# A change to a kernel

A Trainium2 kernel in raw Bass for eight cores. Each change is traced through the code before it is run; then its result is given, and at the end why.

## The inputs

From the reference program:

~~~python
kernel_name = 'mk_vit_tower_postln_d1_tok_img768_r4_0d0924'
~~~

The reference program's inputs, by name, type and shape, before any split over the cores:

~~~text
x: float32 [64, 3, 96, 96]
L0_tok_w: float32 [192, 3, 16, 16]
L0_tok_b: float32 [192]
L0_attn_ln_w: float32 [192]
L0_attn_ln_b: float32 [192]
L0_attn_mf_in_w: float32 [768, 192]
L0_attn_mf_conv_w: float32 [384, 4]
L0_attn_mf_conv_b: float32 [384]
L0_attn_mf_xproj_w: float32 [44, 384]
L0_attn_mf_dt_w: float32 [384, 12]
L0_attn_mf_dt_b: float32 [384]
L0_attn_mf_A_log: float32 [384, 16]
L0_attn_mf_D: float32 [384]
L0_attn_mf_out_w: float32 [192, 384]
L0_attn_mb_in_w: float32 [768, 192]
L0_attn_mb_conv_w: float32 [384, 4]
L0_attn_mb_conv_b: float32 [384]
L0_attn_mb_xproj_w: float32 [44, 384]
L0_attn_mb_dt_w: float32 [384, 12]
L0_attn_mb_dt_b: float32 [384]
L0_attn_mb_A_log: float32 [384, 16]
L0_attn_mb_D: float32 [384]
L0_attn_mb_out_w: float32 [192, 384]
L0_attn_proj_w: float32 [192, 384]
L0_attn_proj_b: float32 [192]
L0_ffn_phi: float32 [192, 64, 1]
L0_ffn_scale: float32 [1]
L0_ffn_w1: float32 [64, 192, 768]
L0_ffn_b1: float32 [64, 768]
L0_ffn_w2: float32 [64, 768, 192]
L0_ffn_b2: float32 [64, 192]
~~~

## The kernel

This version passes the check below. Parts that the changes do not touch are left out, as marked.

~~~python
import concourse.bass as bass
from concourse import mybir
from contextlib import ExitStack
F32, BF16 = mybir.dt.float32, mybir.dt.bfloat16
ALU = mybir.AluOpType
ACT = mybir.ActivationFunctionType
AX = mybir.AxisListType
CORES = 8
ALL_IMAGES, COLORS, SIDE, PATCH = 64, 3, 96, 16
GRID = SIDE // PATCH
M = GRID * GRID
IMAGES = ALL_IMAGES // CORES
T = IMAGES * M
PIXELS = COLORS * PATCH * PATCH
KC = PIXELS // 128
PIECES = 5
PIECE = (CORES - 1) * T // (PIECES - 1)
REST_RING = 3
HALVES = 2
D = 192
DH = D // 2
DI = 2 * D
# ... lines 23 to 29 stand in the diff
XD = SPLIT + DR
BLK = 2 * M
NBLK = T // BLK
EXPERTS, HID = 64, 768
HC = HID // 128
PAIRS = EXPERTS // 2
FOURS = EXPERTS // 4
W1_COLS = 3 * HID
W2_COLS = 2 * HC * D
PAIR_COLS = W1_COLS + W2_COLS
EARLY, MIDDLE, LATE = 7, 1, 3
SLOTS = EARLY + MIDDLE + LATE
# ... lines 42 to 47 left out
BANK = 512
# ... lines 49 to 51 left out
class Tally:
    def __init__(self, sem):
        self.sem, self.n = sem, 0
    def add(self, instruction):
        instruction.then_inc(self.sem, 1)
        self.n += 1
        return self.n
    def settle(self, engine, instruction):
        engine.wait_ge(self.sem, self.add(instruction))
def allocate(nc, stack, buffers, shapes, dtype=F32):
    for name, shape in shapes.items():
        buffers[name] = stack.enter_context(nc.sbuf_tensor(name, shape, dtype))[:]
def semaphores(nc, stack, names):
    return [stack.enter_context(nc.semaphore(name)) for name in names.split()]
def bank(mem, k, cols=BANK, rows=128, off=0):
    return mem.psum[0:rows, k * BANK + off:k * BANK + off + cols]
def two_banks(mem, k, cols, rows=128):
# ... lines 69 to 75 left out
def row_stats(nc, mem, ve, rows_of, made=None, first=1):
    for i in range(NBLK):
        if made and i % 2 == 0:
            ve.wait_ge(made, first + i // 2)
        last = nc.vector.bn_stats(mem.stats[:, i, :], rows_of(i))
    return last
def layernorm_scale(nc, mem, ve, chain, var_ready):
    for i in range(NBLK):
        last = nc.vector.bn_aggr(mem.moments[:, i, :], mem.stats[:, i, :])
    chain.settle(ve, last)
    nc.vector.tensor_scalar(mem.rstd, mem.moments[:, :, 1], 1e-5, None, ALU.add).then_inc(var_ready, 1)
# ... lines 87 to 96 left out
def hold_clock(nc, mem, k, count):
    for _ in range(count):
        nc.tensor.transpose(bank(mem, k, 128), mem.ident, mem.ident)
def load_w1(engine, mem, w, pair, loaded):
    slot = pair % W1_SLOTS
    engine.dma_start(mem.w1_slots[slot], w["experts"][pair][:, 0:W1_COLS]).then_inc(loaded.w1[slot], 16)
def load_w2(engine, mem, w, pair, loaded):
    slot = pair % SLOTS
    engine.dma_start(mem.w2_slots[slot], w["experts"][pair][:, W1_COLS:]).then_inc(loaded.w2[slot], 16)
# ... lines 106 to 108 left out
def patch_stage(nc, mem, w, loaded):
    with ExitStack() as stack:
# ... lines 111 to 127 left out
        def chunk_cols(p, half=None):
            step = KC // HALVES
            return slice(0, KC * tokens(p)) if half is None else slice(half * step * tokens(p), (half + 1) * step * tokens(p))
        def high(p, half=None):
            return upper_halves(mem.x[p][:, chunk_cols(p, half)])
        def rest(p, half=None):
            return mem.x_rest[p % REST_RING][:, chunk_cols(p, half)]
        def middle(p, half=None):
            return upper_halves(rest(p, half))
        def low(p, half=None):
# ... lines 138 to 143 left out
        with nc.Block() as block:
            @block.sync
            def _(sp):
# ... lines 147 to 156 left out
            def _(pool):
# ... lines 158 to 171 left out
            def _(act):
# ... lines 173 to 193 left out
                for half in range(2):
                    act.wait_ge(cols_made, half + 1)
                    nc.scalar.activation(mem.hT[:, half, :], bank(mem, 2 + half, T, DH), ACT.Identity,
                                         bias=mem.ln_b[:, half:half + 1], scale=mem.ln_w[:, half:half + 1]).then_inc(cols_kept, 1)
                act.wait_ge(cols_kept, 2)
            @block.vector
            def _(ve):
                chain = Tally(chain_sem)
                def split(p):
                    ve.wait_ge(x_loaded[p], 16)
                    if p >= REST_RING:
                        ve.wait_ge(acc_made, p - REST_RING + 1)
                    for half in range(HALVES):
                        raw = mem.x[p][:, chunk_cols(p, half)]
                        nc.vector.tensor_tensor(rest(p, half), raw, high(p, half), ALU.subtract).then_inc(rest_made, 1)
                    for half in range(HALVES):
                        ve.wait_ge(rest_made, HALVES * p + half + 1)
                        nc.vector.tensor_tensor(low(p, half), rest(p, half), middle(p, half), ALU.subtract).then_inc(low_made, 1)
# ... lines 212 to 231 left out
                for half in range(2):
                    raw, peak, scale, inverse = mem.tok_raw[:, half], *(x[:, half:half + 1] for x in (mem.wq_max, mem.wq_scale, mem.wq_inv))
# ... lines 234 to 279 left out
            def _(pe):
# ... lines 281 to 302 left out
                nc.tensor.matmul(bank(mem, 4, NARROW, BLK, WIDE), mem.wq_scale[0:NARROW, 1:2].broadcast_to([NARROW, BLK]),
                                 mem.ident[0:NARROW, 0:NARROW], start=False, stop=True, skip_group_check=True).then_inc(ws_made, 1)
# ... lines 305 to 323 left out
                for p in range(PIECES):
# ... lines 325 to 329 left out
                    for kind, of in enumerate((high, middle, low)):
                        if kind == 1:
                            pe.wait_ge(rest_made, HALVES * (p + 1))
# ... lines 333 to 342 left out
                nc.tensor.transpose(bank(mem, 6, 128, 1), mem.one_max, mem.ident).then_inc(spread, 1)
# ... lines 344 to 355 left out
                for half in range(2):
                    for i in range(NBLK):
                        last = nc.tensor.transpose(bank(mem, 2 + half, BLK, DH, i * BLK), mem.hn[:, i, half * DH:(half + 1) * DH],
                                                   mem.ident[0:BLK, 0:BLK])
# ... lines 360 to 386 stand in the diff
            return tile.rearrange("p (c t) -> p c t", c=CH)
        def images(tile):
# ... lines 389 to 398 stand in the diff
            return mem.psum[:, IN_BANK * BANK:IN_BANK * BANK + W]
        with nc.Block() as block:
            @block.sync
# ... lines 402 to 422 stand in the diff
                            at = (2 * d + part) * 2 * DI + col
                            last = nc.tensor.matmul(out, mem.in_wT[:, at:at + 128], mem.hT[:, part, :], start=part == 0, stop=part == 1)
                    elif kind == "xd":
                        pe.wait_ge(silu_done, (d + 1) * CH)
                        for k in range(CH):
                            at = (d * CH + k) * XD
                            last = nc.tensor.matmul(out[0:XD], mem.xproj_wT[:, at:at + XD], chunk(mem.u[d], k), start=k == 0, stop=k == CH - 1)
                    else:
# ... lines 431 to 437 stand in the diff
                    if u >= 1:
                        pe.wait_ge(in_made, u)
                    nc.tensor.matmul(bank(mem, B_BANK, T), mem.pick[:, n:n + 1].broadcast_to([SPLIT, 128]), mem.split[d],
                                     start=True, stop=True).then_inc(b_made, 1)
                def spread_c(u):
                    d, n = divmod(u, NS)
                    if u >= 1:
                        pe.wait_ge(c_kept, u)
                    nc.tensor.matmul(bank(mem, C_BANK, T), mem.pick[:, NS + n:NS + n + 1].broadcast_to([SPLIT, 128]), mem.split[d],
                                     start=True, stop=True).then_inc(c_made, 1)
                def add_y(u):
                    d, n = divmod(u, NS)
                    if u < UNITS - 1:
                        pe.wait_ge(z_made, u + 1)
# ... lines 452 to 465 stand in the diff
                def out_product(d, c, i):
                    pe.wait_ge(gated, 2 * d + (1 if c == 0 else 2))
                    step = nc.tensor.matmul(out_psum(i), mem.gated[d][:, c * T + i * BLK:c * T + (i + 1) * BLK],
# ... lines 469 to 471 left out
                def first_output(k):
                    if k < NBLK:
                        residual(k)
                    elif k < (1 + CH) * NBLK:
# ... lines 476 to 502 stand in the diff
                for k in range(NS - 3, (1 + CH) * NBLK):
                    first_output(k)
                for i in range(NBLK):
                    out_product(1, 0, i)
                for i in range(NBLK):
                    for c in range(1, CH):
                        step = out_product(1, c, i)
                    if i % 2 == 1:
                        step.then_inc(out_made, 1)
            @block.scalar
            def _(act):
                def start_conv(d, c):
                    act.wait_ge(made, job("u", d, c) + 1)
# ... lines 516 to 562 stand in the diff
                    act.wait_ge(c_made, u + 1)
                    if u >= C_ROWS:
# ... lines 565 to 620 stand in the diff
            def _(ve):
                chain, tap = Tally(ve_chain), Tally(tap_chain)
                def taps(d):
                    tap_at = [0] * CH
                    for c, k in ((0, 1), (0, 2), (1, 1), (0, 3), (1, 2), (2, 1), (1, 3), (2, 2), (2, 3)):
                        if k == 1:
                            ve.wait_ge(conv_started, d * CH + c + 1)
# ... lines 628 to 632 left out
                        step = nc.vector.scalar_tensor_tensor(tile[:, :, now], raw[:, :, then], mem.conv_w[:, at:at + 1],
                                                              tile[:, :, now], ALU.mult, ALU.add)
                        if k < 3:
                            tap_at[c] = tap.add(step)
                        else:
# ... lines 638 to 668 stand in the diff
                        ve.wait_ge((dtu0_ready, dtu1_ready)[d], 1)
                    ve.wait_ge(b_made, u + 1)
                    if u >= 1:
                        ve.wait_ge(scanned, u)
                    row = bank(mem, B_BANK, T).unsqueeze(1).broadcast_to([128, CH, T])
                    nc.vector.tensor_tensor(chunks(in_psum()), chunks(mem.dtu[d]), row, ALU.mult).then_inc(in_made, 1)
                def scan(u):
                    ve.wait_ge(in_made, u + 1)
                    ve.wait_ge(decayed, u + 1)
                    if u >= FLOWS:
                        d, n = divmod(u - FLOWS, NS)
                        if n == NS - 1:
# ... lines 681 to 719 stand in the diff
                ve.wait_ge(scanned, UNITS)
                ve.wait_ge(c_kept, UNITS)
                for c in range(CH):
                    tile = chunk(mem.flow[(UNITS - 1) % FLOWS], c)
                    nc.vector.tensor_tensor(tile, tile, mem.c_row[(UNITS - 1) % C_ROWS], ALU.mult).then_inc(last_z_made, 1)
# ... lines 725 to 734 left out
        last = nc.vector.tensor_copy(mem.xs[:, pairs, 2 * e, e * IMAGES:(e + 1) * IMAGES].rearrange("p n (a i) -> p n a i", i=2), wide[:, e, pairs])
# ... lines 736 to 739 left out
        half = slice(e * 64, (e + 1) * 64)
        last = nc.scalar.activation(mem.xs[half, pairs, 1, e * IMAGES:(e + 1) * IMAGES].rearrange("p n (a i) -> p n a i", i=2),
                                    narrow[half, pairs], ACT.Copy)
    return last
def route_stage(nc, mem, w, loaded):
    with ExitStack() as stack:
        (chain_sem, var_ready, std_ready, normed, xn_ready, xn_turned, xn_kept, l_made, lc_made,
         tok_shift, tok_exp, slot_shift, slot_exp, d_ready, d_turned, d_masked, mask_made, c_ready, xs_made) = semaphores(
# ... lines 748 to 752 left out
        lc_psum = bank(mem, 5, NBLK * EXPERTS, BLK).rearrange("p (a n) -> p a n", a=NBLK)
        d_psum = bank(mem, 6, NBLK * EXPERTS, BLK).rearrange("p (a n) -> p a n", a=NBLK)
        c_psum = bank(mem, C_TURNED_BANK, T, EXPERTS)
# ... lines 756 to 761 stand in the diff
                sp.wait_ge(xs_made, 1)
                load_w2(sp, mem, w, SLOTS - 1, loaded)
            @block.gpsimd
            def _(pool):
# ... lines 766 to 776 left out
            def _(ve):
                chain = Tally(chain_sem)
# ... lines 779 to 782 left out
                for i in range(NBLK):
                    nc.vector.tensor_scalar(mem.xn[:, i, :], sums(mem, i), mem.moments[:, i, 0:1], mem.norm[:, i:i + 1],
                                            ALU.subtract, ALU.mult).then_inc(xn_ready, 1)
# ... lines 786 to 796 left out
                nc.vector.tensor_tensor(eT, lT, over_tokens, ALU.subtract).then_inc(tok_shift, 1)
                ve.wait_ge(lc_made, 1)
                chain.settle(ve, nc.vector.tensor_reduce(mem.slot_stat, lc_psum, AX.X, ALU.max))
                nc.vector.tensor_tensor(lc_psum, lc_psum, over_slots, ALU.subtract).then_inc(slot_shift, 1)
# ... lines 801 to 803 left out
                nc.vector.tensor_tensor(eT, eT, over_tokens, ALU.mult).then_inc(d_ready, 1)
# ... lines 805 to 809 left out
                for i in range(2):
                    nc.vector.tensor_scalar(mem.d_pair[:, :, :, i, :], d_psum.rearrange("p a (n e) -> p a e n", e=2), mem.mask[:, i:i + 1],
                                            None, ALU.mult).then_inc(d_masked, 1)
                nc.vector.tensor_tensor(mem.c_soft, lc_psum, over_slots, ALU.mult).then_inc(c_ready, 1)
# ... lines 814 to 816 left out
            def _(act):
# ... lines 818 to 820 left out
                for half in range(2):
                    act.wait_ge(xn_turned, half + 1)
                    nc.scalar.activation(mem.xnT[:, half, :], turn_psum[half], ACT.Copy).then_inc(xn_kept, 1)
# ... lines 824 to 831 left out
            def _(pe):
# ... lines 833 to 870 left out
def expert_stage(nc, mem, w, out, loaded):
    with ExitStack() as stack:
# ... lines 873 to 877 left out
        with nc.Block() as block:
            @block.sync
            def _(sp):
# ... lines 881 to 902 left out
            def _(pe):
# ... lines 904 to 967 left out
                def bias():
# ... lines 969 to 988 left out
            def _(act):
# ... lines 990 to 994 left out
                def keep_ys(g):
# ... lines 996 to 998 left out
                    nc.scalar.activation(mem.ys, bank(mem, DOWN_BANK, D), ACT.Copy).then_inc(ys_kept, 1)
                lay_narrow(nc, mem, slice(2, PAIRS)).then_inc(narrow_laid, 1)
                nc.scalar.activation(mem.cT, bank(mem, C_TURNED_BANK, T, EXPERTS), ACT.Copy).then_inc(c_kept, 1)
# ... lines 1002 to 1009 left out
            def _(ve):
                chain = Tally(chain_sem)
                lay_wide(nc, mem, slice(2, PAIRS)).then_inc(wide_laid, 1)
                for g in range(FOURS):
# ... lines 1014 to 1020 left out
                    for hh in range(2):
                        for a in range(2):
# ... lines 1023 to 1025 left out
                            nc.vector.tensor_tensor(dst.rearrange("p t (e b) -> p t e b", e=2), src.rearrange("p t (e b) -> p t e b", e=2),
                                                    b1.unsqueeze(3).broadcast_to([128, 3, 2, IMAGES]), ALU.add).then_inc(biased, 1)
# ... lines 1028 to 1030 left out
                    nc.vector.tensor_tensor(mem.share.rearrange("p (b t) -> p b t", t=M), bank(mem, SHARE_BANK, T).rearrange("p (b t) -> p b t", t=M),
                                            mem.owner.unsqueeze(2).broadcast_to([128, IMAGES, M]), ALU.mult).then_inc(share_kept, 1)
# ... lines 1033 to 1035 left out
def build(nc, w, out):
    buffers = {}
    with ExitStack() as stack:
        buffers["psum"] = stack.enter_context(nc.psum_tensor("psum", [128, 8 * BANK], F32))[:]
# ... lines 1040 to 1047 left out
        size = KC * PIECE
        buffers["x_rest"] = [early[:, k * size:(k + 1) * size] for k in range(REST_RING)]
        lows = early[:, REST_RING * size:REST_RING * size + X_COLS // 2].bitcast(BF16)
        buffers["x_low"] = [lows[:, 0:KC * T]] + [lows[:, KC * (T + p * PIECE):KC * (T + (p + 1) * PIECE)] for p in range(PIECES - 1)]
        assert REST_RING * size + X_COLS // 2 <= EARLY * PAIR_COLS - X_COLS
        slots = [early[:, s * PAIR_COLS:(s + 1) * PAIR_COLS] for s in range(EARLY)]
# ... lines 1054 to 1060 stand in the diff
        assert 3 * W >= W1_COLS
        allocate(nc, mixer, buffers, {
# ... lines 1063 to 1069 stand in the diff
                "tok_raw": [128, 2, PIXELS], "packout": [DH, sum(PACKOUT.values())], "ones": [128, 128], "tok_ab": [128, 2],
                "wq_max": [128, 2], "wq_scale": [128, 2], "wq_inv": [128, 2], "f_max": [128, 2, PIECES - 1], "f_min": [128, 2, PIECES - 1],
                "ends": [128, 2, 2], "one_max": [128, 1], "own_peak": [BLK, 1], "top_max": [1, 1], "q_scale": [BLK, 1], "q_inv": [BLK, 1],
                "ws_row": [BLK, D], "b_row": [BLK, D], "h": [BLK, NBLK, D], "hn": [BLK, NBLK, D], "proj_bias": [BLK, D],
                "phi_sq": [DH, 2 * EXPERTS], "phi_n2": [DH, EXPERTS], "phi_scale": [DH, 1]})
# ... lines 1075 to 1090 stand in the diff
        buffers["xnT"] = last[0:DH, cut:cut + 2 * T].rearrange("p (h t) -> p h t", h=2)
        buffers["eT"] = last[0:EXPERTS, cut + 2 * T:cut + 3 * T]
        assert cut + 3 * T <= W2_COLS
        rows = buffers["rows"][0:BLK]
# ... lines 1095 to 1102 stand in the diff
            "ys": [128, D], "share": [128, T]})
        at = 0
        for name, cols in (("up_out", HID // 2), ("biased", HC * 32), ("hidden", HC * 32)):
# ... lines 1106 to 1108 left out
        mem = type("Memory", (), buffers)
        loaded = type("Loaded", (), {part: semaphores(nc, stack, " ".join(f"loaded_{part}_{s}" for s in range(W1_SLOTS)))
# ... lines 1111 to 1123 left out
    def both(name, p, turn=False):
# ... lines 1125 to 1165 left out
~~~

## The check

Each version is built for the chip and then run in the instruction-level simulator with its race detector on. The run must end, and the outputs must be finite and agree with the reference within bounds. A version can fail by a data race, a semaphore race, a deadlock, NaN or inf, wrong values, a read of memory that it has not written, or a refusal by the build. The simulator fills memory that was never written with NaN and refuses most reads of bytes that still belong to an earlier tile. The race detector takes semaphore waits and drains, with what follows from them, as order. Queue order serves between TensorE's matmuls and transposes, except in the row-tile case below; on another engine it does not order a compute instruction's write after an earlier compute instruction's read, whatever the distance. It also counts as data races, when nothing orders them, two engines on one PSUM bank and 32-partition quadrant, reads included; two matmuls from different row tiles of one tiling mode into one bank and quadrant; and two Pool instructions in which different Q7 cores both read or both write the same 16 partitions, the cores being counted from each operand's start partition. A wait on an engine's compute instruction covers its earlier compute instructions. Most reads of SBUF or PSUM bytes last written under another tensor's name are refused, padding included.

## Change 1, to the kernel above

~~~diff
--- before.py
+++ after.py
@@ -23,7 +23,7 @@
 CH = DI // 128
 W = CH * T
 HALF = W // 2
-C_ROWS, FLOWS = 3, 3
+C_ROWS, DECAYS, FLOWS = 3, 3, 4
 NS, DR = 16, 12
 BC = 2 * NS
 SPLIT = 3 * BC
@@ -360,27 +360,30 @@
                     last.then_inc(cols_made, 1)
                 hold_clock(nc, mem, 7, 4)
 Y_BANK, B_BANK, C_BANK, IN_BANK = (0, 6), 2, 3, 4
-SKIP_UNITS = (8, 10, 12, 14)
-PRELUDE = ([("u", d, c) for d in range(2) for c in range(CH)] + [("z", 0, 0), ("z", 0, 1), ("xd", 0, 0), ("z", 0, 2)]
-           + [("dt", 0, c) for c in range(CH)] + [("z", 1, 0), ("xd", 1, 0), ("z", 1, 1), ("z", 1, 2)]
-           + [("dt", 1, c) for c in range(CH)])
-READERS = {("u", 0): "v", ("u", 1): "v", ("z", 0): "a", ("z", 1): "a", ("xd", 0): "v", ("xd", 1): "v", ("dt", 0): "av", ("dt", 1): "v"}
+PRELUDE = ([("u", d, c) for d in range(2) for c in range(CH)] + [("z", 0, 0), ("xd", 0, 0)] + [("dt", 0, c) for c in range(CH)])
+READERS = {"u": "v", "z": "a", "xd": "v", "dt": "av"}
+LAZY = ([("z", 0, 1), ("z", 0, 2), ("xd", 1, 0)] + [("dt", 1, c) for c in range(CH)] + [("z", 1, c) for c in range(CH)])
+LAZY_BANK = 6
+PE_LAZY = {3: (2,), 5: (3, 4), 6: (5,), 12: (6, 7), 13: (8,)}
+SKIP_UNITS = {8: (0, 0), 10: (0, 1), NS + 4: (1, 0), NS + 6: (1, 1)}
 def mixer_stage(nc, mem, w, loaded):
     with ExitStack() as stack:
-        (made, act_freed, ve_freed, conv_started, conv_done, tap_chain, silu_done, xd_kept, high_kept, split_ready, exp_done, err_done, less_error,
-         logged, sized, dt0_ready, dt1_ready, dtu0_ready, dtu1_ready, skip_ready, b_made, c_made, c_kept, decayed, in_made,
-         scanned, z_made, last_z_made, y_added, y_whole, zeroed, gated, out_made, ve_chain, rest_made) = semaphores(
+        (made, act_freed, ve_freed, lazy_made, lazy_freed, conv_started, conv_done, tap_chain, silu_done, xd_kept, high_kept, split_ready,
+         split_chain, exp_done, one_made, err_done, less_error, logged, sized, dt0_ready, dt1_ready, dtu0_ready, dtu1_ready, skip_ready,
+         b_made, c_made, c_kept, decayed, in_made, scanned, z_made, last_z_made, y_added, y_whole, zeroed, gate1_ready, gated, out_made,
+         ve_chain, rest_made) = semaphores(
             nc, stack, " ".join("m_" + x for x in (
-                "made act_freed ve_freed conv_started conv_done tap_chain silu xd_kept high_kept split_ready exp err less_error "
-                "logged sized dt0_ready dt1_ready dtu0_ready dtu1_ready skip b_made c_made c_kept decayed in_made "
-                "scanned z_made last_z y_added y_whole zeroed gated out_made ve_chain rest").split()))
+                "made act_freed ve_freed lazy_made lazy_freed conv_started conv_done tap_chain silu xd_kept high_kept split_ready "
+                "split_chain exp one_made err less_error logged sized dt0_ready dt1_ready dtu0_ready dtu1_ready skip "
+                "b_made c_made c_kept decayed in_made scanned z_made last_z y_added y_whole zeroed gate1 gated out_made "
+                "ve_chain rest").split()))
         UNITS = 2 * NS
         def job(*what):
             return PRELUDE.index(what)
         def job_bank(*what):
             return (job(*what) + 6) % 8
         def freed(j, engine):
-            return sum(engine in READERS[kind, d] for kind, d, _ in PRELUDE[:j + 1])
+            return sum(engine in READERS[kind] for kind, _, _ in PRELUDE[:j + 1])
         def chunk(tile, c):
             return tile[:, c * T:(c + 1) * T]
         def chunks(tile):
@@ -389,10 +392,13 @@
             return tile.rearrange("p (b t) -> p b t", t=M)
         def half(tile, a):
             return tile[:, a * HALF:(a + 1) * HALF]
-        def t_exp(d):
-            return mem.flow[2 * d]
-        def t_one(d):
-            return (mem.flow[1], mem.dtu[1])[d]
+        def lazy(*what):
+            return LAZY.index(what)
+        def lazy_bank(*what):
+            return bank(mem, LAZY_BANK + lazy(*what) % 2, T)
+        t_exp = (mem.flow[0], mem.gate[1])
+        t_one = (mem.flow[1], mem.dtu[1])
+        t_log = (mem.flow[2], mem.dtu[1])
         def out_psum(i):
             return bank(mem, i // 2, D, BLK, (i % 2) * D)
         def in_psum():
@@ -402,21 +408,15 @@
             def _(sp):
                 for pair in range(EARLY):
                     load_pair(sp, mem, w, pair, loaded)
-                sp.wait_ge(made, len(PRELUDE))
+                load_w1(sp, mem, w, SLOTS, loaded)
+                sp.wait_ge(lazy_made, len(LAZY))
                 for pair in range(EARLY, EARLY + MIDDLE):
                     load_pair(sp, mem, w, pair, loaded)
-                load_w1(sp, mem, w, SLOTS, loaded)
-                load_w2(sp, mem, w, EARLY + MIDDLE, loaded)
                 sp.wait_ge(gated, 2)
                 load_w1(sp, mem, w, EARLY + MIDDLE, loaded)
             @block.tensor
             def _(pe):
-                def project(j):
-                    kind, d, c = PRELUDE[j]
-                    if j >= 8:
-                        pe.wait_ge(act_freed, freed(j - 8, "a"))
-                        pe.wait_ge(ve_freed, freed(j - 8, "v"))
-                    out = bank(mem, job_bank(kind, d, c), T)
+                def product(out, kind, d, c):
                     if kind in "uz":
                         col = (c + (CH if kind == "z" else 0)) * 128
                         for part in range(2):
@@ -431,7 +431,16 @@
                         pe.wait_ge(xd_kept, d + 1)
                         last = nc.tensor.matmul(out, mem.dt_wT[SPLIT:XD, d * DI + c * 128:d * DI + (c + 1) * 128], mem.xd[d][SPLIT:XD],
                                                 start=True, stop=True)
-                    last.then_inc(made, 1)
+                    return last
+                def project(j):
+                    if j >= 8:
+                        pe.wait_ge(act_freed, freed(j - 8, "a"))
+                        pe.wait_ge(ve_freed, freed(j - 8, "v"))
+                    product(bank(mem, job_bank(*PRELUDE[j]), T), *PRELUDE[j]).then_inc(made, 1)
+                def project_lazy(k):
+                    if k >= 2:
+                        pe.wait_ge(lazy_freed, k - 1)
+                    product(lazy_bank(*LAZY[k]), *LAZY[k]).then_inc(lazy_made, 1)
                 def spread_b(u):
                     d, n = divmod(u, NS)
                     pe.wait_ge(split_ready, d + 1)
@@ -452,14 +461,14 @@
                     for a in range(2):
                         if u == UNITS - 1:
                             pe.wait_ge(last_z_made, CH - 1 + a)
-                        last = nc.tensor.matmul(bank(mem, Y_BANK[d] + a, HALF), mem.ident, half(mem.flow[u % FLOWS], a), start=u == 0, stop=n == NS - 1)
+                        last = nc.tensor.matmul(bank(mem, Y_BANK[d] + a, HALF), mem.ident, half(mem.flow[u % FLOWS], a), start=n == 0, stop=n == NS - 1)
                         if n == NS - 1:
                             last.then_inc(y_whole, 1)
                     if n < NS - 1:
                         last.then_inc(y_added, 1)
                 def add_skip(d, a):
                     pe.wait_ge(skip_ready, d * CH + CH - 1 + a)
-                    nc.tensor.matmul(bank(mem, Y_BANK[d] + a, HALF), mem.ident, half(mem.gated[d], a), start=d == 1, stop=False)
+                    nc.tensor.matmul(bank(mem, Y_BANK[d] + a, HALF), mem.ident, half(mem.gated[d], a), start=False, stop=False)
                 def residual(i):
                     pe.wait_ge(gated, 1)
                     nc.tensor.matmul(out_psum(i), mem.ident[0:BLK, 0:BLK], mem.h2[:, i, :], start=i % 2 == 0, stop=False, skip_group_check=True)
@@ -476,27 +485,27 @@
                         out_product(0, *divmod(k - NBLK, NBLK))
                 for j in range(len(PRELUDE)):
                     project(j)
-                pe.wait_ge(act_freed, freed(job("z", 1, CH - 1), "a"))
-                hold_clock(nc, mem, job_bank("z", 1, CH - 1), 40)
-                pe.wait_ge(act_freed, freed(job("z", 1, 1), "a"))
-                pe.wait_ge(ve_freed, freed(job("z", 1, 1), "v"))
+                for c in range(2):
+                    pe.wait_ge(act_freed, freed(job("dt", 0, c), "a"))
+                    pe.wait_ge(ve_freed, freed(job("dt", 0, c), "v"))
+                    project_lazy(c)
                 spread_b(0)
                 spread_c(0)
-                hold_clock(nc, mem, job_bank("z", 1, CH - 1), 30)
                 for u in range(UNITS):
                     if u + 1 < UNITS:
                         spread_b(u + 1)
+                        spread_c(u + 1)
+                    for k in PE_LAZY.get(u, ()):
+                        project_lazy(k)
                     if u == 1:
                         pe.wait_ge(act_freed, freed(len(PRELUDE) - 1, "a"))
                         pe.wait_ge(ve_freed, freed(len(PRELUDE) - 1, "v"))
-                    if u + 1 < UNITS:
-                        spread_c(u + 1)
+                    if u == NS + 1:
+                        pe.wait_ge(lazy_freed, len(LAZY))
                     if u > 0:
                         add_y(u - 1)
                     if u in SKIP_UNITS:
-                        add_skip(*divmod(SKIP_UNITS.index(u), 2))
-                    if u == 5:
-                        hold_clock(nc, mem, Y_BANK[1], 4)
+                        add_skip(*SKIP_UNITS[u])
                     if NS + 1 < u < UNITS - 1:
                         first_output(u - NS - 2)
                 add_y(UNITS - 1)
@@ -516,47 +525,70 @@
                     nc.scalar.activation(chunk(mem.u[d], c), bank(mem, job_bank("u", d, c), T), ACT.Identity,
                                          bias=mem.conv_b[:, d * CH + c:d * CH + c + 1],
                                          scale=mem.conv_w[:, (d * CH + c) * 4 + 3:(d * CH + c) * 4 + 4]).then_inc(conv_started, 1)
-                def silu_channels(d):
-                    for c in range(CH):
-                        act.wait_ge(conv_done, d * CH + c + 1)
-                        nc.scalar.activation(chunk(mem.u[d], c), chunk(mem.u[d], c), ACT.Silu).then_inc(silu_done, 1)
+                def silu_channel(d, c):
+                    act.wait_ge(conv_done, d * CH + c + 1)
+                    nc.scalar.activation(chunk(mem.u[d], c), chunk(mem.u[d], c), ACT.Silu).then_inc(silu_done, 1)
                 def silu_gate(d, c):
-                    act.wait_ge(made, job("z", d, c) + 1)
-                    nc.scalar.activation(chunk(mem.gate[d], c), bank(mem, job_bank("z", d, c), T), ACT.Silu).then_inc(act_freed, 1)
+                    if (d, c) == (0, 0):
+                        act.wait_ge(made, job("z", 0, 0) + 1)
+                        nc.scalar.activation(chunk(mem.gate[0], 0), bank(mem, job_bank("z", 0, 0), T), ACT.Silu).then_inc(act_freed, 1)
+                    else:
+                        act.wait_ge(lazy_made, lazy("z", d, c) + 1)
+                        nc.scalar.activation(chunk(mem.gate[d], c), lazy_bank("z", d, c), ACT.Silu).then_inc(lazy_freed, 1)
+                def keep_z(c):
+                    act.wait_ge(lazy_made, lazy("z", 1, c) + 1)
+                    act.wait_ge(less_error, 1)
+                    nc.scalar.activation(chunk(mem.gate[1], c), lazy_bank("z", 1, c), ACT.Copy).then_inc(lazy_freed, 1)
+                def silu_kept():
+                    act.wait_ge(lazy_freed, len(LAZY))
+                    nc.scalar.activation(mem.gate[1], mem.gate[1], ACT.Silu).then_inc(gate1_ready, 1)
                 def keep_xd(d):
-                    act.wait_ge(made, job("xd", d, 0) + 1)
-                    xd_psum = bank(mem, job_bank("xd", d, 0), T, XD)
+                    if d == 0:
+                        act.wait_ge(made, job("xd", 0, 0) + 1)
+                        xd_psum = bank(mem, job_bank("xd", 0, 0), T, XD)
+                    else:
+                        act.wait_ge(lazy_made, lazy("xd", 1, 0) + 1)
+                        xd_psum = lazy_bank("xd", 1, 0)[0:XD]
                     nc.scalar.activation(mem.xd[d][SPLIT:XD], xd_psum[SPLIT:XD], ACT.Copy).then_inc(xd_kept, 1)
                     nc.scalar.activation(mem.split[d], xd_psum[0:SPLIT], ACT.Copy).then_inc(high_kept, 1)
+                    if d == 1:
+                        nc.scalar.activation(mem.xd[1][0:SPLIT], xd_psum[0:SPLIT], ACT.Copy).then_inc(lazy_freed, 1)
                 def skip(d, c):
                     act.wait_ge((dtu0_ready, dtu1_ready)[d], 1)
                     nc.scalar.activation(chunk(mem.gated[d], c), chunk(mem.u[d], c), ACT.Copy,
                                          scale=mem.d_skip[:, d * CH + c:d * CH + c + 1]).then_inc(skip_ready, 1)
-                def sizes():
-                    for c in range(CH):
-                        act.wait_ge(made, job("dt", 0, c) + 1)
-                        nc.scalar.activation(chunk(t_exp(0), c), bank(mem, job_bank("dt", 0, c), T), ACT.Abs,
-                                             bias=mem.dt_b[:, c:c + 1]).then_inc(act_freed, 1)
+                def size(c):
+                    act.wait_ge(made, job("dt", 0, c) + 1)
+                    nc.scalar.activation(chunk(t_exp[0], c), bank(mem, job_bank("dt", 0, c), T), ACT.Abs,
+                                         bias=mem.dt_b[:, c:c + 1]).then_inc(act_freed, 1)
+                def size_and_rest(c):
+                    act.wait_ge(lazy_made, lazy("dt", 1, c) + 1)
+                    dt_psum, bias = lazy_bank("dt", 1, c), mem.dt_b[:, CH + c:CH + c + 1]
+                    nc.scalar.activation(chunk(t_exp[1], c), dt_psum, ACT.Abs, bias=bias).then_inc(sized, 1)
+                    nc.scalar.activation(chunk(mem.dt[1], c), dt_psum, ACT.Relu, bias=bias).then_inc(lazy_freed, 1)
                 def exp_sizes(d):
                     if d == 0:
                         act.wait_ge(act_freed, freed(job("dt", 0, CH - 1), "a"))
                     else:
                         act.wait_ge(sized, CH)
-                    nc.scalar.activation(t_exp(d), t_exp(d), ACT.Exp, scale=(-1.0, 1.0)[d]).then_inc(exp_done, 1)
+                    nc.scalar.activation(t_exp[d], t_exp[d], ACT.Exp, scale=-1.0).then_inc(exp_done, 1)
                 def log_sizes(d):
-                    act.wait_ge(err_done, d + 1)
-                    nc.scalar.activation(t_one(d), t_one(d), ACT.Ln).then_inc(logged, 1)
+                    if d == 0:
+                        act.wait_ge(one_made, 1)
+                    else:
+                        act.wait_ge(err_done, 1)
+                    nc.scalar.activation(t_log[d], t_one[d], ACT.Ln).then_inc(logged, 1)
                 def decay(u):
                     d, n = divmod(u, NS)
                     act.wait_ge((dt0_ready, dt1_ready)[d], 1)
-                    if n < 2:
-                        act.wait_ge(zeroed, 2 * d + n + 1)
+                    if n < DECAYS:
+                        act.wait_ge(zeroed, DECAYS * d + n + 1)
                     live = slice(1, M) if d == 0 else slice(0, M - 1)
-                    if u >= 2:
-                        act.wait_ge(scanned, u - 1)
+                    if u >= DECAYS:
+                        act.wait_ge(scanned, u - DECAYS + 1)
                     for c in range(CH):
                         at = (d * CH + c) * NS + n
-                        last = nc.scalar.activation(images(chunk(mem.decay[u % 2], c))[:, :, live], images(chunk(mem.dt[d], c))[:, :, live],
+                        last = nc.scalar.activation(images(chunk(mem.decay[u % DECAYS], c))[:, :, live], images(chunk(mem.dt[d], c))[:, :, live],
                                                     ACT.Exp, scale=mem.a_neg[:, at:at + 1])
                     last.then_inc(decayed, 1)
                 def keep_c(u):
@@ -565,56 +597,105 @@
                         act.wait_ge(z_made, u - C_ROWS + 1)
                     nc.scalar.activation(mem.c_row[u % C_ROWS], bank(mem, C_BANK, T), ACT.Copy).then_inc(c_kept, 1)
                 act.preload_act_table(ACT.Silu)
-                for d in range(2):
-                    for c in range(CH):
-                        start_conv(d, c)
-                silu_channels(0)
+                for c in range(CH):
+                    start_conv(0, c)
+                start_conv(1, 0)
+                silu_channel(0, 0)
+                start_conv(1, 1)
+                silu_channel(0, 1)
+                silu_channel(0, 2)
+                start_conv(1, 2)
                 silu_gate(0, 0)
-                silu_gate(0, 1)
                 keep_xd(0)
-                silu_gate(0, 2)
-                silu_channels(1)
-                sizes()
-                silu_gate(1, 0)
-                keep_xd(1)
-                silu_gate(1, 1)
-                silu_gate(1, 2)
                 act.preload_act_table(ACT.Exp)
+                for c in range(CH):
+                    size(c)
                 exp_sizes(0)
-                exp_sizes(1)
-                nc.scalar.activation(mem.dt[1], mem.dt[1], ACT.Relu).then_inc(rest_made, 1)
-                for d in range(2):
-                    log_sizes(d)
+                act.preload_act_table(ACT.Ln)
+                log_sizes(0)
+                act.preload_act_table(ACT.Exp)
                 decay(0)
+                decay(1)
                 for u in range(UNITS):
-                    if u < UNITS - 1:
-                        decay(u + 1)
                     keep_c(u)
-                    if 6 <= u < 6 + 2 * CH:
-                        skip(*divmod(u - 6, CH))
+                    if u + 2 < UNITS:
+                        decay(u + 2)
+                    if u == 1:
+                        for c in range(CH):
+                            silu_channel(1, c)
+                        silu_gate(0, 1)
+                        silu_gate(0, 2)
+                        act.preload_act_table(ACT.Exp)
+                    if 2 <= u < 2 + CH:
+                        skip(0, u - 2)
+                    if u == 4:
+                        keep_xd(1)
+                    if u == 6:
+                        size_and_rest(0)
+                        size_and_rest(1)
+                    if u == 7:
+                        size_and_rest(2)
+                        exp_sizes(1)
+                    if u == 11:
+                        act.preload_act_table(ACT.Ln)
+                        log_sizes(1)
+                        act.preload_act_table(ACT.Exp)
+                    if u == 13:
+                        keep_z(0)
+                        keep_z(1)
+                    if u == 14:
+                        keep_z(2)
+                    if NS <= u < NS + CH:
+                        skip(1, u - NS)
+                    if u == NS + 5:
+                        silu_kept()
+                        act.preload_act_table(ACT.Exp)
                 act.preload_act_table(ACT.Sqrt)
             @block.gpsimd
             def _(pool):
+                chain = Tally(split_chain)
+                mid, low = slice(BC, 2 * BC), slice(2 * BC, SPLIT)
                 def z(u):
                     pool.wait_ge(scanned, u + 1)
+                    if NS - DECAYS <= u < NS:
+                        nc.gpsimd.memset(images(mem.decay[u % DECAYS])[:, :, M - 1:M], 0.0).then_inc(zeroed, 1)
                     pool.wait_ge(c_kept, u + 1)
                     nc.gpsimd.tensor_tensor(chunks(mem.flow[u % FLOWS]), chunks(mem.flow[u % FLOWS]),
                                             mem.c_row[u % C_ROWS].unsqueeze(1).broadcast_to([128, CH, T]), ALU.mult).then_inc(z_made, 1)
-                for k in range(2):
+                def lower_parts(d):
+                    nc.gpsimd.tensor_copy(mem.split[d][mid], mem.xd[d][mid])
+                    chain.settle(pool, nc.gpsimd.tensor_copy(mem.split[d][low], mem.xd[d][low]))
+                    nc.gpsimd.tensor_tensor(mem.split[d][low], mem.xd[d][low], mem.split[d][low], ALU.subtract).then_inc(split_ready, 1)
+                for k in range(DECAYS):
                     nc.gpsimd.memset(images(mem.decay[k])[:, :, 0:1], 0.0).then_inc(zeroed, 1)
-                for d in range(2):
-                    pool.wait_ge(err_done, d + 1)
-                    if d == 0:
-                        pool.wait_ge(ve_freed, freed(job("dt", 0, CH - 1), "v"))
-                    else:
-                        pool.wait_ge(rest_made, 1)
-                    nc.gpsimd.tensor_tensor(mem.dt[d], mem.dt[d], t_exp(d), ALU.subtract).then_inc(less_error, 1)
-                pool.wait_ge(logged, 2)
-                pool.wait_ge(less_error, 2)
-                nc.gpsimd.tensor_tensor(mem.dt[1], mem.dt[1], t_one(1), ALU.add).then_inc(dt1_ready, 1)
+                pool.wait_ge(ve_freed, freed(job("xd", 0, 0), "v"))
+                lower_parts(0)
                 for u in range(UNITS - 1):
                     z(u)
-                    if u == 4:
+                    if u == 5:
+                        pool.wait_ge(high_kept, 2)
+                        pool.wait_ge(lazy_freed, lazy("xd", 1, 0) + 1)
+                        chain.settle(pool, nc.gpsimd.tensor_tensor(mem.xd[1][0:SPLIT], mem.xd[1][0:SPLIT], mem.split[1], ALU.subtract))
+                    if u == 6:
+                        lower_parts(1)
+                    if u == 7:
+                        pool.wait_ge(exp_done, 2)
+                        nc.gpsimd.tensor_scalar(t_one[1], t_exp[1], 1.0, None, ALU.add).then_inc(one_made, 1)
+                    if u == 8:
+                        pool.wait_ge(lazy_freed, lazy("dt", 1, CH - 1) + 1)
+                        nc.gpsimd.tensor_tensor(mem.dt[1], mem.dt[1], t_exp[1], ALU.add).then_inc(rest_made, 1)
+                    if u == 9:
+                        pool.wait_ge(one_made, 2)
+                        pool.wait_ge(rest_made, 1)
+                        nc.gpsimd.tensor_scalar(t_exp[1], t_one[1], 1.0, None, ALU.subtract).then_inc(err_done, 1)
+                    if u == 10:
+                        pool.wait_ge(err_done, 1)
+                        nc.gpsimd.tensor_tensor(mem.dt[1], mem.dt[1], t_exp[1], ALU.subtract).then_inc(less_error, 1)
+                    if u == 12:
+                        pool.wait_ge(logged, 2)
+                        pool.wait_ge(less_error, 1)
+                        nc.gpsimd.tensor_tensor(mem.dt[1], mem.dt[1], t_log[1], ALU.add).then_inc(dt1_ready, 1)
+                    if u == 13:
                         pool.wait_ge(dt1_ready, 1)
                         nc.gpsimd.tensor_tensor(mem.dtu[1], mem.dt[1], mem.u[1], ALU.mult).then_inc(dtu1_ready, 1)
             @block.vector
@@ -638,31 +719,26 @@
                             step.then_inc(conv_done, 1)
                             ve.wait_ge(conv_done, d * CH + c + 1)
                             ve.sem_inc(ve_freed, 1)
-                def split_rest(d):
-                    mid, low = slice(BC, 2 * BC), slice(2 * BC, SPLIT)
-                    ve.wait_ge(high_kept, d + 1)
-                    nc.vector.tensor_tensor(mem.xd[d][0:SPLIT], bank(mem, job_bank("xd", d, 0), T, SPLIT), mem.split[d],
+                def split_rest():
+                    ve.wait_ge(high_kept, 1)
+                    nc.vector.tensor_tensor(mem.xd[0][0:SPLIT], bank(mem, job_bank("xd", 0, 0), T, SPLIT), mem.split[0],
                                             ALU.subtract).then_inc(ve_freed, 1)
-                    ve.wait_ge(ve_freed, freed(job("xd", d, 0), "v"))
-                    nc.vector.tensor_copy(mem.split[d][mid], mem.xd[d][mid])
-                    chain.settle(ve, nc.vector.tensor_copy(mem.split[d][low], mem.xd[d][low]))
-                    nc.vector.tensor_tensor(mem.split[d][low], mem.xd[d][low], mem.split[d][low], ALU.subtract).then_inc(split_ready, 1)
-                def biased_size(c):
-                    ve.wait_ge(made, job("dt", 1, c) + 1)
-                    nc.vector.tensor_scalar(chunk(mem.dt[1], c), bank(mem, job_bank("dt", 1, c), T), mem.dt_b[:, CH + c:CH + c + 1], None,
-                                            ALU.add).then_inc(ve_freed, 1)
-                def less_size(c):
-                    ve.wait_ge(ve_freed, freed(job("dt", 1, c), "v"))
-                    nc.vector.scalar_tensor_tensor(chunk(t_exp(1), c), chunk(mem.dt[1], c), -1.0, chunk(mem.dt[1], c),
-                                                   ALU.mult, ALU.min).then_inc(sized, 1)
                 def rest_of_size(c):
-                    ve.wait_ge(act_freed, freed(job("dt", 0, c), "a"))
+                    ve.wait_ge(made, job("dt", 0, c) + 1)
                     nc.vector.tensor_scalar(chunk(mem.dt[0], c), bank(mem, job_bank("dt", 0, c), T), mem.dt_b[:, c:c + 1], 0.0,
                                             ALU.add, ALU.max).then_inc(ve_freed, 1)
-                def one_plus_exp(d):
-                    ve.wait_ge(exp_done, d + 1)
-                    chain.settle(ve, nc.vector.tensor_scalar(t_one(d), t_exp(d), 1.0, None, ALU.add))
-                    nc.vector.scalar_tensor_tensor(t_exp(d), t_one(d), 1.0, t_exp(d), ALU.subtract, ALU.subtract).then_inc(err_done, 1)
+                def steps():
+                    ve.wait_ge(exp_done, 1)
+                    nc.vector.tensor_scalar(t_one[0], t_exp[0], 1.0, None, ALU.add).then_inc(one_made, 1)
+                    ve.wait_ge(one_made, 1)
+                    chain.settle(ve, nc.vector.scalar_tensor_tensor(t_exp[0], t_one[0], 1.0, t_exp[0], ALU.subtract, ALU.subtract))
+                    ve.wait_ge(ve_freed, freed(job("dt", 0, CH - 1), "v"))
+                    chain.settle(ve, nc.vector.tensor_tensor(mem.dt[0], mem.dt[0], t_exp[0], ALU.subtract))
+                    ve.wait_ge(logged, 1)
+                    nc.vector.tensor_tensor(mem.dt[0], mem.dt[0], t_log[0], ALU.add).then_inc(dt0_ready, 1)
+                    ve.wait_ge(split_ready, 1)
+                    ve.wait_ge(dt0_ready, 1)
+                    nc.vector.tensor_tensor(mem.dtu[0], mem.dt[0], mem.u[0], ALU.mult).then_inc(dtu0_ready, 1)
                 def state_in(u):
                     d, n = divmod(u, NS)
                     if n == 0:
@@ -681,39 +757,25 @@
                             ve.wait_ge(y_whole, 2)
                         else:
                             ve.wait_ge(y_added, u - FLOWS + 1 - d)
-                    if u == 2:
-                        ve.wait_ge(dt1_ready, 1)
                     order = slice(None, None, 1) if u < NS else slice(W - 1, None, -1)
                     tile = mem.flow[u % FLOWS]
-                    nc.vector.tensor_tensor_scan(tile[:, order], mem.decay[u % 2][:, order], in_psum()[:, order], 0.0,
+                    nc.vector.tensor_tensor_scan(tile[:, order], mem.decay[u % DECAYS][:, order], in_psum()[:, order], 0.0,
                                                  ALU.mult, ALU.add).then_inc(scanned, 1)
                 def gate(d, a):
                     ve.wait_ge(y_whole, 2 * d + a + 1)
+                    if d == 0:
+                        ve.wait_ge(lazy_freed, lazy("z", 0, CH - 1) + 1)
+                    else:
+                        ve.wait_ge(gate1_ready, 1)
                     nc.vector.tensor_tensor(half(mem.gated[d], a), bank(mem, Y_BANK[d] + a, HALF), half(mem.gate[d], a), ALU.mult).then_inc(gated, 1)
                 taps(0)
                 taps(1)
-                split_rest(0)
+                split_rest()
                 for c in range(CH):
                     rest_of_size(c)
-                split_rest(1)
-                biased_size(0)
-                biased_size(1)
-                less_size(0)
-                biased_size(2)
-                less_size(1)
-                less_size(2)
-                one_plus_exp(0)
-                one_plus_exp(1)
-                ve.wait_ge(logged, 1)
-                ve.wait_ge(less_error, 1)
-                nc.vector.tensor_tensor(mem.dt[0], mem.dt[0], t_one(0), ALU.add).then_inc(dt0_ready, 1)
-                ve.wait_ge(dt0_ready, 1)
-                nc.vector.tensor_tensor(mem.dtu[0], mem.dt[0], mem.u[0], ALU.mult).then_inc(dtu0_ready, 1)
+                steps()
                 for u in range(UNITS):
                     state_in(u)
-                    if u in (NS - 1, NS):
-                        ve.wait_ge(scanned, u)
-                        nc.vector.memset(images(mem.decay[(u - 1) % 2])[:, :, M - 1:M], 0.0).then_inc(zeroed, 1)
                     scan(u)
                     if u in (NS + 2, NS + 3):
                         gate(0, u - NS - 2)
@@ -756,6 +818,7 @@
         with nc.Block() as block:
             @block.sync
             def _(sp):
+                load_w2(sp, mem, w, EARLY + MIDDLE, loaded)
                 for pair in range(EARLY + MIDDLE + 1, SLOTS - 1):
                     load_pair(sp, mem, w, pair, loaded)
                 load_w1(sp, mem, w, SLOTS - 1, loaded)
@@ -1054,7 +1117,7 @@
         with ExitStack() as prelude:
             allocate(nc, prelude, buffers, {"pack96": [DH, sum(PACK96.values())], "dt_wT": [XD, 2 * DI], "hT": [DH, 2, T]})
             buffers |= parts(buffers["pack96"], PACK96)
-        allocate(nc, stack, buffers, {"middle_slot": [128, MIDDLE * PAIR_COLS], "w1_slot": [128, W1_COLS], "w2_slot": [128, W2_COLS]})
+        allocate(nc, stack, buffers, {"middle_slot": [128, MIDDLE * PAIR_COLS], "w1_slot": [128, W1_COLS]})
         slots += [buffers["middle_slot"]]
         mixer = stack.enter_context(ExitStack())
         allocate(nc, mixer, buffers, {"dt0": [128, W], "dtu0": [128, W], "gate0": [128, W]})
@@ -1063,7 +1126,6 @@
             "pack128": [128, sum(PACK128.values())], "a_neg": [128, 2 * CH * NS], "mix_wT": [128, 2, CH, D], "dtu1": [128, W]})
         allocate(nc, mixer, buffers, {"pick": [SPLIT, BC]}, BF16)
         buffers |= parts(buffers["pack128"], PACK128)
-        buffers["xd"] = [buffers["dtu0"][0:XD, d * T:(d + 1) * T] for d in range(2)]
         buffers["xproj_wT"] = buffers["dtu1"][:, 0:2 * CH * XD]
         with ExitStack() as before:
             allocate(nc, before, buffers, {
@@ -1075,16 +1137,16 @@
             allocate(nc, before, buffers, {"tok_wT": [128, KC, D]}, BF16)
             buffers |= parts(buffers["packout"], PACKOUT)
         with ExitStack() as during:
-            names = ("u0", "u1", "decay0", "decay1", *(f"flow{i}" for i in range(FLOWS)), "dt1", "gate1")
-            allocate(nc, during, buffers, {**{x: [128, W] for x in names}, **{f"c_row{i}": [128, T] for i in range(C_ROWS)}})
+            names = ("u0", "u1", "decay0", "decay1", "flow0", "flow1", "flow2", "flow3", "dt1", "gate1", "decay2")
+            allocate(nc, during, buffers, {**{x: [128, W] for x in names}, **{f"c_row{i}": [128, T] for i in range(C_ROWS)}, "xd1": [XD, T]})
+            buffers["xd"] = [buffers["dtu0"][0:XD, 0:T], buffers["xd1"]]
             allocate(nc, during, buffers, {"split0": [SPLIT, T], "split1": [SPLIT, T]}, BF16)
-        for x, n in (("u", 2), ("decay", 2), ("flow", FLOWS), ("dt", 2), ("dtu", 2), ("gate", 2), ("c_row", C_ROWS), ("split", 2)):
+        for x, n in (("u", 2), ("decay", DECAYS), ("flow", FLOWS), ("dt", 2), ("dtu", 2), ("gate", 2), ("c_row", C_ROWS), ("split", 2)):
             buffers[x] = [buffers[f"{x}{i}"] for i in range(n)]
         buffers["gated"] = buffers["u"]
         mixer.close()
-        late = stack.enter_context(nc.sbuf_tensor("late_slots", [128, W1_COLS + (LATE - 1) * PAIR_COLS], F32))[:]
-        late_w1, late = late[:, 0:W1_COLS], late[:, W1_COLS:]
-        slots += [None] + [late[:, s * PAIR_COLS:(s + 1) * PAIR_COLS] for s in range(LATE - 1)]
+        late = stack.enter_context(nc.sbuf_tensor("late_slots", [128, LATE * PAIR_COLS], F32))[:]
+        slots += [late[:, s * PAIR_COLS:(s + 1) * PAIR_COLS] for s in range(LATE)]
         last = slots[SLOTS - 1][:, W1_COLS:]
         cut = NBLK * D
         buffers["xn"] = last[0:BLK, 0:cut].rearrange("p (i d) -> p i d", i=NBLK)
@@ -1095,8 +1157,8 @@
         cut = NBLK * EXPERTS
         buffers["c_soft"] = rows[:, 0:cut].rearrange("p (i n) -> p i n", i=NBLK)
         buffers["d_pair"] = rows[:, cut:cut + NBLK * 4 * PAIRS].rearrange("p (i e b n) -> p i e b n", i=NBLK, e=2, b=2)
-        buffers["w1_slots"] = [late_w1 if slot is None else slot[:, 0:W1_COLS] for slot in slots] + [buffers["w1_slot"]]
-        buffers["w2_slots"] = [buffers["w2_slot"] if slot is None else slot[:, W1_COLS:] for slot in slots]
+        buffers["w1_slots"] = [slot[:, 0:W1_COLS] for slot in slots] + [buffers["w1_slot"]]
+        buffers["w2_slots"] = [slot[:, W1_COLS:] for slot in slots]
         allocate(nc, stack, buffers, {
             "xs": [128, PAIRS, 3, 2 * IMAGES], "cT": [EXPERTS, T], "mask": [BLK, 2], "owner4": [128, 4, IMAGES], "owner2": [128, 2, IMAGES],
             "owner": [128, IMAGES], "norm": [BLK, NBLK], "tok_stat": [EXPERTS, IMAGES], "slot_stat": [BLK, NBLK],
~~~

### Trace

1. The diff in order.
- Constants: `DECAYS` 3 is new; `FLOWS` 3→4.
- `PRELUDE` shrinks to 11 jobs. `LAZY` has 9 jobs on banks 6 and 7. `READERS` is keyed by kind, and `SKIP_UNITS` becomes a dict.
- Semaphores: `lazy_made`, `lazy_freed`, `split_chain`, `one_made` and `gate1_ready` are new.
- `t_exp`, `t_one`, `t_log` become tuples over flow, gate and dtu.
- SP: `load_w1(SLOTS)` moves ahead of the wait; the w2 load of pair 8 moves to the route stage.
- PE: `product`, `project_lazy`, reordered spreads, `start=n == 0`.
- ACT: silu, size, exp, log and z work is spread over units; decay uses three tiles.
- Pool: `lower_parts`, the direction-1 softplus chain, and the decay memsets.
- VE: `rest_of_size` waits on `made`; `steps` replaces the old chain; `gate` gains waits.
- Buffers: `w2_slot` removed; `flow3`, `decay2`, `xd1` added; `late` is three full slots.

2. Space. CH = 3, T = 288, W = 864, so a W tile is 3456 B. The `during` group gains 2·3456 + 1152 = 8064 B and loses the 9216 B `w2_slot`. In the late phase `late` grows by 9216 B and `w2_slot` frees 9216 B. Neither peak grows.

3. Could the early `load_w1(SLOTS)` hit prelude bytes? `w1_slot` starts 18432 B into the region of the closed prelude. The visible parts there are `in_wT` 12288 B, `dt_wT` 3072 B and `hT` 2304 B, in all 17664 B. The rest of `PACK96` is left out, so this stays undecided.

4. `load_w1(8)` after `gated >= 2` writes 2304 columns over dt0, dtu0, gate0 (2592 columns). Readers: `decay(15)` is done, since scan 15 waits `decayed`; `state_in` and `gate(0, ·)` precede the increment on VE. `xd[1]` no longer lives in dtu0. Closed.

5. Prelude banks, `(j + 6) % 8`: the u jobs take 6, 7, 0, 1, 2, 3; z00 takes 4; xd takes 5; dt(0,0..2) take 6, 7, 0. Project(8) waits `ve_freed >= 1`; VE increments that after `conv_done`, and its taps waited on `conv_started`, so ACT's read of bank 6 is covered too. Totals: freed(10,"a") = 4, freed(10,"v") = 6 + 1 + 3 = 10. VE increments number 3 + 3 + 1 + 3. They agree.

6. Who reads the dt(0, c) banks? ACT, in `size(c)`: `act.wait_ge(made, job("dt", 0, c) + 1)`, then `activation(chunk(t_exp[0], c), bank(mem, job_bank("dt", 0, c), T), ACT.Abs, ...).then_inc(act_freed, 1)`. VE, in `rest_of_size(c)`: `ve.wait_ge(made, job("dt", 0, c) + 1)`, then `tensor_scalar(chunk(mem.dt[0], c), bank(mem, job_bank("dt", 0, c), T), ...).then_inc(ve_freed, 1)`. The removed line was `ve.wait_ge(act_freed, freed(job("dt", 0, c), "a"))`; it alone held VE behind ACT.

7. Does another edge order these two reads? For c = 0 both wait `made >= 9` on bank 6, all 128 partitions.
- ACT before `size(0)`: `keep_xd(0)` increments `xd_kept` and `high_kept`, followed by a table preload. Nothing there waits on a VE result later than the conv.
- VE before `rest_of_size(0)`: `split_rest` waits `high_kept >= 1`, which covers ACT only up to `keep_xd(0)`.
- VE's first wait reaching past `size` is `exp_done >= 1` in `steps`, after all three reads. ACT's next dependence on VE is `one_made >= 1`, after all three sizes.
So `size(0)` and `rest_of_size(0)` are unordered on bank 6, c = 1 likewise on bank 7, and c = 2 on bank 0. The Trainium skill's PSUM page states that ScalarE and VectorE accesses to one bank and quadrant at once raise the collision error, read against read included. The check counts that as a data race.

8. Other double readers. xd(0) on bank 5: VE waits `high_kept`, and ACT's two reads come first. Closed. Direction 1: both reads of `size_and_rest` are on ACT. Closed. u banks: VE follows `conv_started`. Closed.

9. Lazy deadlock check. k = 2 at PE unit 3 waits `lazy_freed >= 1` and `silu_done >= 6`, both from ACT u = 1. k = 5 at unit 6 waits `lazy_freed >= 4`, from ACT u = 6, whose `keep_c(6)` uses a product PE issued in unit 5. k = 8 at unit 13 waits 7, from `keep_z(0)`; ACT gets there through `keep_c(13)`, whose row PE issued in unit 12. No cycle.

10. Direction-1 softplus on Pool: dt = relu + e; t_exp = one − 1; dt −= t_exp; dt += log(one). It equals the former formula. `rest_made`, `err_done` and `less_error` order the reuse of gate1, and `keep_z` waits `less_error`. `dtu1` overwrites `xproj_wT` only after `exp_done >= 2`, which follows `lazy_made >= 3`. Closed.

11. Decay tiles: memsets after scans 13, 14, 15 raise `zeroed` to 4, 5, 6; `decay(16 + n)` waits 3 + n + 1. They match.

12. Pool partition offsets. The `split[d][mid]` copy covers partitions 32:64, with cores counted from 32, so cores 0 and 1. The preceding instructions, the decay memsets or `z(6)`, cover 128 partitions, where cores 2 and 3 serve 32:64. No Pool wait on `zeroed` or `z_made` stands between. The GPSIMD page warns that consecutive Pool instructions do not order the cores. The bytes differ, so whether this counts depends on how the detector reads "the same 16 partitions". It is a possible second fault of the same kind.

13. Weighing. The bank sharing of step 7 holds with no ordering path at all, is met in the prelude, and has one cause: the dropped `act_freed` wait. Step 12 is less certain and also falls under races. No deadlock or wrong formula appeared. The expected first failure is a data race between ACT's Abs and VE's add/max reads of the dt(0, 0) bank.

Verdict before the run: it fails with a data race (chance of passing: 4 in 100).

### Result

The version failed with a data race.

~~~text
PsumBankConflict: PSUM bank conflict (core 0): DVE READ(psum) and the earlier Activation READ(psum) both use PSUM bank 6, partitions 0-31, and nothing orders them: the earlier instruction is Activation instruction #28 and engine DVE is only synchronized with Activation instructions through #27.
Prior Instruction I-1114 : ACT Activation wait:S[m_made]>=9 out=[dt.float32@flow0_set:[[864, 128], [1, 288]]] in=[dt.float32@psum_set+3072:[[4096, 128], [1, 288]], dt.float32@pack128_set+30:[[138, 128], [1, 1]], 1, 0] func=ActivationFunctionType.Abs  update:S[m_act_freed]++1
Current Instruction I-1617 : DVE TensorScalarPtr wait:S[m_made]>=9 out=[dt.float32@dt0_set:[[864, 128], [1, 288]]] in=[dt.float32@psum_set+3072:[[4096, 128], [1, 288]], dt.float32@pack128_set+30:[[138, 128], [1, 1]], 0] op0=AluOpType.add reverse0=False op1=AluOpType.max reverse1=False apply_transpose=False is_tensor_scalar_addr=False is_scalar_tensor_tensor=False is_tensor_tensor_scan=False negate_second_output=False  update:S[m_ve_freed]++1
~~~

## Trying a fix

Steps 6 and 7 found this fault: Activation #28 is `size(0)`'s Abs, the DVE `TensorScalarPtr` is `rest_of_size(0)`, and both wait only `m_made` >= 9. VE must wait for `act_freed`. Step 12's Pool hazard gets waits as well: `zeroed` and `z_made` before `lower_parts`, `split_ready` before `z(7)`.

~~~diff
--- before.py
+++ after.py
@@ -669,4 +669,5 @@
                 for k in range(DECAYS):
                     nc.gpsimd.memset(images(mem.decay[k])[:, :, 0:1], 0.0).then_inc(zeroed, 1)
+                pool.wait_ge(zeroed, DECAYS)
                 pool.wait_ge(ve_freed, freed(job("xd", 0, 0), "v"))
                 lower_parts(0)
@@ -678,5 +679,7 @@
                         chain.settle(pool, nc.gpsimd.tensor_tensor(mem.xd[1][0:SPLIT], mem.xd[1][0:SPLIT], mem.split[1], ALU.subtract))
                     if u == 6:
+                        pool.wait_ge(z_made, 7)
                         lower_parts(1)
+                        pool.wait_ge(split_ready, 2)
                     if u == 7:
                         pool.wait_ge(exp_done, 2)
@@ -725,5 +728,5 @@
                                             ALU.subtract).then_inc(ve_freed, 1)
                 def rest_of_size(c):
-                    ve.wait_ge(made, job("dt", 0, c) + 1)
+                    ve.wait_ge(act_freed, freed(job("dt", 0, c), "a"))
                     nc.vector.tensor_scalar(chunk(mem.dt[0], c), bank(mem, job_bank("dt", 0, c), T), mem.dt_b[:, c:c + 1], 0.0,
                                             ALU.add, ALU.max).then_inc(ve_freed, 1)
~~~

The `act_freed` waits become 2, 3 and 4: one for `silu_gate(0, 0)`, then one per size. Each also implies the matmul is done, and no size waits on VE's later work, so no cycle arises. The Pool waits name counts that Pool's own earlier instructions raise: 3, 7 and 2. After `lower_parts(0)`, `z(0)` is already ordered through `scanned`. The main remaining risk is the early `load_w1` against the left-out columns of `PACK96`, or another hidden race. Chance of passing: 77 in 100.

The patched version passed the check.

The run confirms that with the `act_freed` waits and the three Pool waits the version passes; it was not run on a chip. The `act_freed` hunk cures the reported fault by restoring the removed wait, so VE's read of each dt(0, c) bank no longer overlaps ACT's; the rest of the change stands. No run tested the Pool hunks alone: whether the check needed them is not proven. The hazard that they order fits the check's wording and is real on trn2: one instruction serves partitions 32:64 with cores 2 and 3, the other with cores 0 and 1.

## Why change 1 failed

The rule is in the message and on the Trainium skill's PSUM page: two engines on one bank and quadrant must be ordered, reads against reads included. Before the change, `ve.wait_ge(act_freed, freed(job("dt", 0, c), "a"))` supplied that order.

A chip can be harmed too: the page reports status 1004 and wrong data for colliding ScalarE and VectorE reads when the two overlap in time, and here one matmul releases both with no wait to keep them apart.

The trace in hindsight. The forecast was right, and steps 6 and 7 decided it. Recounted: 11 jobs, banks 6, 7, 0 for dt, `freed` totals 4 and 10, 9 lazy jobs, and 2304 of 2592 columns; all agree. Step 3 left the rest of `PACK96` open because its lines are left out; the patched version keeps the early `load_w1`, and its pass closes that doubt for the simulator. Step 12's Pool doubt: the patched version waits on `zeroed` and `z_made` before `lower_parts` and on `split_ready` after `lower_parts(1)`, and so orders those instructions; whether the check would have reported them was not run.

To carry over. When a change swaps a wait on another engine's read of a PSUM bank for a wait on the producing matmul, list every reader of that bank and find the wait that orders each pair on different engines that share a 32-partition quadrant, reads against reads included.
